# A change to a kernel

A Trainium2 kernel in raw Bass. Each change is traced through the code before it is run; then its result is given, and at the end why.

## The reference

~~~python
import numpy as np
import jax
import jax.numpy as jnp
def _softmax(x, axis=-1):
    return jax.nn.softmax(x, axis=axis)
def _gelu(x):
    return jax.nn.gelu(x, approximate=True)
def _silu(x):
    return jax.nn.silu(x)
def _sigmoid(x):
    return jax.nn.sigmoid(x)
def _layernorm(x, axis=-1, eps=1e-05):
    m = jnp.mean(x, axis=axis, keepdims=True)
    v = jnp.var(x, axis=axis, keepdims=True)
    return (x - m) / jnp.sqrt(v + eps)
def _scatter_add(tgt, idx, src, axis=0):
    return tgt.at[idx].add(src)
def _segment_sum(src, seg, n):
    return jax.ops.segment_sum(src, seg, n)
kernel_name = 'mk_adj_preln_d1_adj_r2_c8da03'
def setup_inputs(seed: int=0):
    np.random.seed(seed)
    _w = jnp.asarray
    def _rec_inputs():
        import jax
        import jax.numpy as jnp
        _gk = jax.random.key(seed)
        x = -0.006082 + 1.001 * jax.random.normal(jax.random.fold_in(_gk, 1), (8192, 64), jnp.float32)
        _a = jax.random.bernoulli(jax.random.fold_in(_gk, 2), 0.000488281, (8192, 8192))
        adj = _a.astype(jnp.int32)
        return (x, adj)
    x, adj = _rec_inputs()
    def _L0_gnn_setup():
        import jax, jax.numpy as jnp
        import numpy as np
        ALPHA = 0.2
        NEG_INF = -9000000000000000.0
        key = jax.random.key(seed)
        k1, k2, k3, k4 = jax.random.split(key, 4)
        N, F_IN, F_OUT = (512, 64, 64)
        h = jax.random.normal(k1, (N, F_IN), dtype=jnp.float32)
        adj = jax.random.randint(k2, (N, N), 0, 2, dtype=jnp.int32)
        lim_W = 1.414 * np.sqrt(6.0 / (F_IN + F_OUT))
        W = jax.random.uniform(k3, (F_IN, F_OUT), minval=-lim_W, maxval=lim_W, dtype=jnp.float32)
        lim_a = 1.414 * np.sqrt(6.0 / (2 * F_OUT + 1))
        a = jax.random.uniform(k4, (2 * F_OUT, 1), minval=-lim_a, maxval=lim_a, dtype=jnp.float32)
        return {'h': h, 'adj': adj, 'W': W, 'a': a}
    _L0_gnn_all = _L0_gnn_setup()
    _L0_gnn_in = {k: v for k, v in _L0_gnn_all.items() if k in ('W', 'a')}
    del _L0_gnn_all
    return {'x': x, 'adj': adj, 'L0_gnn_W': _L0_gnn_in['W'], 'L0_gnn_a': _L0_gnn_in['a']}
def reference(x, adj, L0_gnn_W, L0_gnn_a):
    import jax
    import jax.numpy as jnp
    def _L0_gnn_ref(h, adj, W, a):
        import jax, jax.numpy as jnp
        import numpy as np
        ALPHA = 0.2
        NEG_INF = -9000000000000000.0
        F_OUT = W.shape[1]
        Wh = h @ W
        a1, a2 = (a[:F_OUT, 0], a[F_OUT:, 0])
        e = (Wh @ a1)[:, None] + (Wh @ a2)[None, :]
        e = jax.nn.leaky_relu(e, negative_slope=ALPHA)
        scores = jnp.where(adj > 0, e, jnp.float32(NEG_INF))
        attention = jax.nn.softmax(scores, axis=1)
        h_prime = attention @ Wh
        return jax.nn.elu(h_prime)
    h = jnp.maximum(_layernorm(x, axis=-1), 0.0)
    x = x + _L0_gnn_ref(h, adj, L0_gnn_W, L0_gnn_a)
    return x
_drawn_inputs = setup_inputs
def setup_inputs(seed=0):
    import zlib
    import numpy as np
    out = dict(_drawn_inputs(seed))
    spreads = {}
    factors = {}
    for name, (base, spread) in spreads.items():
        noise = np.random.default_rng([zlib.crc32(name.encode()), seed]).standard_normal(out[name].shape)
        drawn = base * np.exp(spread * noise) if base else spread * noise
        out[name] = jnp.asarray(drawn.astype(out[name].dtype))
    for name, factor in factors.items():
        out[name] = (out[name] * factor).astype(out[name].dtype)
    return out
~~~

## The kernel

This version passes the check below. Parts that the changes do not touch are left out, as marked.

~~~python
from contextlib import ExitStack
import concourse.bass as bass
from concourse import mybir
ALU = mybir.AluOpType
ACT = mybir.ActivationFunctionType
AX = mybir.AxisListType
F32 = mybir.dt.float32
BF16 = mybir.dt.bfloat16
F16 = mybir.dt.float16
I32 = mybir.dt.int32
P = 128
ALPHA = 0.2
EPS = 1e-5
BIG = 2.0 ** 40
TOP = 2.0 ** 15
# ... lines 16 to 22 stand in the diff
    FP = 2 * FE
    JB = N // P
    K = 4
    G = JB // K
    WI = P * K
    E = 2
    WU = E * WI
    UC = 2
    CJ = UC * E * P
    RC = 4
    RU = 4
# ... lines 34 to 41 stand in the diff
            return ctx.enter_context(nc.sbuf_tensor(name, shape, dt))
        def sem(name):
            return ctx.enter_context(nc.semaphore(name))
        adj_ring = sb("adj_ring", [P, RC, K, CJ], I32)
        san = sb("san", [P, RC, K, CJ], BF16)
        srow = sb("srow", [P, N])
        Wh = sb("Wh", [P, JB, FX])
        V = sb("V", [P, JB, 3 * FP], F16)
        rings = sb("rings", [P, 2 * RU + BU, WU], BF16)
# ... lines 51 to 70 stand in the diff
        ext = sb("ext", [P, 3])
        norm2 = sb("norm2", [F, 1])
        ext2 = sb("ext2", [3, 1])
        extd = sb("extd", [3, 3])
        lim = sb("lim", [P, 8])
        uu = sb("uu", [P, 4, JB])
        nt = sb("nt", [P, JB])
        bt = sb("bt", [P, JB])
        yy = sb("yy", [P, JB, 2])
# ... lines 80 to 86 stand in the diff
        parts = sb("parts", [P, K, 2, FE])
        sums = sb("sums", [P, K, FE])
        fixd = sb("fixd", [P, K, FE])
        lone = sb("lone", [P, K])
        rden = sb("rden", [P, K])
        hp = sb("hp", [P, K, F])
        neg = sb("neg", [P, K, F])
        res = sb("res", [P, K, F])
        psum = ctx.enter_context(nc.psum_tensor("psum", [P, 8, 512], F32))
# ... lines 96 to 103 stand in the diff
        s_sum = sem("sum_ready")
        s_nm = sem("minus_mean_ready")
        s_xc = sem("centred")
        s_sq = sem("squares_ready")
# ... lines 108 to 120 stand in the diff
        s_norm = sem("norms_of_W_step")
        s_sq2 = sem("bound_ready")
        s_u = sem("u_written")
        s_us = sem("u_scaled")
        s_small = sem("small_columns_ready")
        s_yy = sem("exponents_ready")
        s_ab = sem("alpha_beta_ready")
        s_umin = sem("umin_ready")
        s_flag = sem("flag_ready")
        s_ab4 = sem("alpha_beta_of_low_parts_ready")
        s_Y = [sem(f"Y_{h}_ready") for h in range(2)]
        s_hi = [sem(f"high_{h}_ready") for h in range(2)]
        s_lo = [sem(f"low_{h}_ready") for h in range(2)]
        s_V = sem("V_negated")
        s_tree = sem("tree_step")
        s_adj = [sem(f"adj_loaded_{s}") for s in range(RC)]
        s_san = [sem(f"chunk_sanitized_{s}") for s in range(RC)]
        s_T = [sem(f"unit_transposed_{u}") for u in range(BU)]
        s_mask = sem("masks_written")
        s_stepA = sem("steps_written_by_ScalarE")
        s_stepV = sem("steps_written_by_VectorE")
        s_up = sem("ups_written")
        s_P = [sem(f"unit_multiplied_{u}") for u in range(RU)]
# ... lines 144 to 151 left out
        s_exp = sem("exp_ready")
        s_res = sem("result_ready")
        s_out = sem("out_stored")
        ONE = 1
        STEPS = 9
# ... lines 157 to 183 stand in the diff
                nc.gpsimd.memset(ident[:, :], 0.0).then_inc(s_id0, 1)
# ... lines 185 to 190 stand in the diff
                pool.wait_ge(s_id0, 2)
# ... lines 192 to 208 stand in the diff
                while w >= 1:
                    pool.wait_ge(s_tree, n)
                    nc.gpsimd.tensor_tensor(tree[:, 0:w, :], tree[:, 0:w, :], tree[:, w:2 * w, :],
                                            ALU.add).then_inc(s_tree, 1)
                    w, n = w // 2, n + 1
                pool.wait_ge(s_ab, 1)
                nc.gpsimd.tensor_scalar(ab[:, :, :, 1], ab[:, :, :, 0], 1.0 / SPLIT, None, ALU.mult).then_inc(s_ab4, 1)
                pool.wait_ge(s_ab4, 1)
                for g in range(G):
                    def after(k):
                        pool.wait_ge(s_fix, ONE + g * STEPS + k)
# ... lines 220 to 222 left out
                    nc.gpsimd.tensor_tensor(acc_v, acc_v, ab[:, g * K:(g + 1) * K].rearrange("p k s h -> p (k s h)")
                                            .unsqueeze(2).to_broadcast([P, 4 * K, FE]), ALU.mult).then_inc(s_fix, 1)
                    after(1)
                    acc_h = acc_sb[:, :, :].rearrange("p k (s h f) -> p (k s) h f", h=2, f=FE)
                    nc.gpsimd.tensor_tensor(parts[:, :, :, :].rearrange("p k s f -> p (k s) f"), acc_h[:, :, 0],
                                            acc_h[:, :, 1], ALU.add).then_inc(s_fix, 1)
                    after(2)
                    nc.gpsimd.tensor_tensor(sums[:, :, :], parts[:, :, 0], parts[:, :, 1], ALU.add).then_inc(s_fix, 1)
# ... lines 231 to 233 left out
                    nc.gpsimd.tensor_tensor(fixd[:, :, :], lone[:, :].unsqueeze(2).to_broadcast([P, K, FE]),
                                            tot[:, :].unsqueeze(1).to_broadcast([P, K, FE]), ALU.mult).then_inc(s_fix, 1)
                    after(5)
                    nc.gpsimd.tensor_tensor(fixd[:, :, :], fixd[:, :, :], sums[:, :, :], ALU.add).then_inc(s_fix, 1)
                    pool.wait_ge(s_rden, g + 1)
                    nc.gpsimd.tensor_tensor(hp[:, :, :], fixd[:, :, 0:F], rden[:, :].unsqueeze(2).to_broadcast([P, K, F]),
                                            ALU.mult).then_inc(s_fix, 1)
                    after(7)
                    nc.gpsimd.tensor_scalar(neg[:, :, :], hp[:, :, :], 0.0, None, ALU.min).then_inc(s_neg, 1)
                    nc.gpsimd.tensor_scalar(hp[:, :, :], hp[:, :, :], 0.0, -1.0, ALU.max, ALU.add).then_inc(s_fix, 1)
                    after(8)
                    pool.wait_ge(s_xg, 16 * g + 16)
                    nc.gpsimd.tensor_tensor(hp[:, :, :], hp[:, :, :], xg[:, :, :], ALU.add).then_inc(s_fix, 1)
# ... lines 247 to 250 left out
                    nc.gpsimd.tensor_tensor(res[:, :, :], hp[:, :, :], neg[:, :, :], ALU.add).then_inc(s_res, 1)
                    pool.wait_ge(s_res, g + 1)
                    pool.dma_start(out_v[g], res[:, :, :]).then_inc(s_out, 16)
                pool.wait_ge(s_out, 16 * G)
            @block.scalar
            def _(act):
# ... lines 257 to 304 stand in the diff
                        act.wait_ge(s_up, m * BU + u + 1)
                        act.wait_ge(s_adj[s], 16 * m + 16)
                        act.wait_ge(s_T[UC * s + UC - 1], ONE + m)
                        nc.scalar.activation(san[:, s], adj_ring[:, s], ACT.Relu).then_inc(s_san[s], 1)
                        for e in range(E):
                            last = nc.scalar.activation(step[:, u, e * WI:(e + 1) * WI], srow[:, bass.ds(g * WI, WI)],
                                                        ACT.Relu, bias=bt[:, bass.ds(q * BU * E + u * E + e, 1)],
                                                        scale=BIG)
                        last.then_inc(s_stepA, 1)
                def copy_sums(g):
                    act.wait_ge(s_group, g + 1)
                    act.wait_ge(s_fix, ONE + g * STEPS)
                    nc.scalar.activation(tot[:, 0:F], total_ps, ACT.Copy).then_inc(s_tot, 1)
                    for k in range(K):
                        nc.scalar.activation(acc_sb[:, k], acc[k], ACT.Copy).then_inc(s_evac, 1)
                    act.wait_ge(s_evac, K + (g + 1) * K)
                    act.wait_ge(s_tot, g + 1)
                    act.sem_inc(s_accsb, 1)
# ... lines 323 to 336 stand in the diff
                    prepare((g + 1) * QG + 1, g + 1, 1)
                    prepare((g + 1) * QG + 2, g + 1, 2)
                    exp_part(g)
                    prepare((g + 1) * QG + 3, g + 1, 3)
                copy_sums(G - 1)
                exp_part(G - 1)
            @block.vector
# ... lines 344 to 382 stand in the diff
                dve.wait_ge(s_ext, 2)
                nc.vector.tensor_scalar(ext[:, 1:2], ext[:, 1:2], -1.0, None, ALU.mult).then_inc(s_ext, 1)
                dve.wait_ge(s_extp, 1)
                nc.vector.tensor_reduce(ext2[:, 0:1], psum[0:3, 0, 0:P], AX.X, ALU.max).then_inc(s_ext, 1)
                dve.wait_ge(s_ext, 4)
                nc.vector.tensor_scalar(extd[:, :], ident[0:3, 0:3], ext2[:, 0:1], None, ALU.mult).then_inc(s_ext, 1)
                dve.wait_ge(s_extp, 2)
                nc.vector.tensor_copy(lim[:, 0:3], psum[:, 0, P:P + 3]).then_inc(s_ext, 1)
                dve.wait_ge(s_ext, 6)
                nc.vector.tensor_scalar(lim[:, 3:4], lim[:, 0:1], -1.0, None, ALU.mult)
                nc.vector.tensor_scalar(lim[:, 4:5], lim[:, 0:1], -ALPHA, None, ALU.mult)
# ... lines 394 to 399 stand in the diff
                nc.vector.tensor_scalar(yy[:, :, 1], yy[:, :, 0], -1.0, 0.0, ALU.mult, ALU.min).then_inc(s_ext, 1)
# ... lines 401 to 466 stand in the diff
                    masks(g + 1, 2, QG - 2)
                invert(G - 1)
            @block.tensor
# ... lines 470 to 514 stand in the diff
                    pe.wait_ge(s_mask, m * BU + u + 1)
                    for e in range(E):
                        for k in range(K):
                            c = (u % UC) * E + e
                            b = e * K + k
                            last = nc.tensor.transpose(adjT[u % RU][:, b * P:(b + 1) * P],
# ... lines 521 to 526 stand in the diff
                        for k in range(K):
                            b = e * K + k
                            nc.tensor.matmul(acc[k][:, FP:2 * FP], mask[:, u % RU, b * P:(b + 1) * P],
                                             v[:, 2 * FP:3 * FP], start=False, stop=False, skip_group_check=True)
                            last = nc.tensor.matmul(acc[k], up[:, u % RU, b * P:(b + 1) * P], v[:, 0:2 * FP],
                                                    start=False, stop=False, skip_group_check=True)
                    last.then_inc(s_P[u % RU], 1)
                def body(m, q, last=False):
                    for u in range(BU):
                        if u + LEAD < BU:
                            transpose_unit(m, u + LEAD)
                        elif not last:
                            transpose_unit(m + 1, u + LEAD - BU)
                        multiply_unit(m, u, q)
                def open_group(g):
                    for k in range(K):
                        pe.wait_ge(s_evac, g * K + k + 1)
# ... lines 544 to 557 stand in the diff
                        body(g * QG + q, q)
                    close_group()
                open_group(G - 1)
                with pe.Fori(0, QG - 1) as q:
                    body((G - 1) * QG + q, q)
                body(G * QG - 1, QG - 1, last=True)
                close_group()
        A = adj_ring[:, :, :, :].rearrange("p s k j -> p (s k j)")
        score = flat
        trow = srow
# ... lines 568 to 594 left out
        with nc.Block() as general:
            @general.sync
            def _(sp):
                with sp.If(needed(sp)):
                    sp.sem_inc(g_out, ONE)
                    with sp.Fori(0, JB) as i:
                        sp.wait_ge(g_read, ONE + i)
                        sp.dma_start(A, adj[bass.ds(i * P, P), :]).then_inc(g_adj, 16)
                        sp.wait_ge(g_res, ONE + i)
                        sp.dma_start(xt, x[bass.ds(i * P, P), :]).then_inc(g_x, 16)
            @general.scalar
            def _(act):
                with act.If(needed(act)):
# ... lines 608 to 610 left out
                    with act.Fori(0, JB) as i:
                        act.wait_ge(g_dve, i * DSTEPS + 6)
                        for r in range(NR):
                            nc.scalar.activation(score[:, r * Q:(r + 1) * Q], score[:, r * Q:(r + 1) * Q], ACT.Exp,
                                                 bias=rowmax).then_inc(g_prob, 1)
# ... lines 616 to 624 left out
            def _(dve):
                with dve.If(needed(dve)):
# ... lines 627 to 635 left out
                    with dve.Fori(0, JB) as i:
# ... lines 637 to 664 left out
                        nc.vector.tensor_scalar(hpt, hpt, 0.0, -1.0, ALU.max, ALU.add).then_inc(g_fin, 1)
                        dve.wait_ge(g_fin, 2 * i + 1)
                        nc.vector.tensor_tensor(hpt, hpt, negt, ALU.add).then_inc(g_fin, 1)
                        dve.wait_ge(g_fin, 2 * i + 2)
                        dve.wait_ge(g_x, 16 * i + 16)
                        dve.wait_ge(g_out, ONE + 16 * i)
                        nc.vector.tensor_tensor(rest, hpt, xt, ALU.add).then_inc(g_res, 1)
            @general.tensor
            def _(pe):
                with pe.If(needed(pe)):
                    for r in range(NR):
                        if r >= 2:
                            pe.wait_ge(g_even if r % 2 == 0 else g_odd, r // 2)
                        for j in range(RR):
                            jb = r * RR + j
                            last = nc.tensor.transpose(half[r % 2][:, j // 4, (j % 4) * P:(j % 4 + 1) * P],
                                                       Wh[:, jb, F + 1:FX].to_broadcast([P, P]), ident[:, :])
                        last.then_inc(g_round, 1)
                    pe.wait_ge(g_even, 4)
                    pe.wait_ge(g_odd, 2)
                    with pe.Fori(0, JB) as i:
                        pe.wait_ge(g_res, ONE + i)
                        for r in range(NR):
                            pe.wait_ge(g_prob, i * NR + r + 1)
                            if r >= 2:
                                pe.wait_ge(g_even if r % 2 == 0 else g_odd, (4 if r % 2 == 0 else 2) + 2 * i + r // 2)
                            for j in range(RR):
                                jb = r * RR + j
                                last = nc.tensor.transpose(half[r % 2][:, j // 4, (j % 4) * P:(j % 4 + 1) * P],
                                                           score[:, jb * P:(jb + 1) * P], ident[:, :])
                            last.then_inc(g_round, 1)
                        pe.wait_ge(g_even, 4 + 2 * i + 2)
                        pe.wait_ge(g_odd, 2 + 2 * i + 2)
                        for jb in range(JB):
                            last = nc.tensor.matmul(acc1, probT[:, jb * P:(jb + 1) * P], Wh1[:, jb, :],
                                                    start=jb == 0, stop=jb == JB - 1)
                        last.then_inc(g_acc, 1)
_INS = ["x", "adj", "L0_gnn_W", "L0_gnn_a"]
def kernel(**inputs):
    import numpy as np
    import concourse.bacc as bacc
    from concourse.bass_utils import run_bass_kernel_spmd
    nc = bacc.Bacc("TRN2", target_bir_lowering=False, num_devices=1)
    arrays, args = {}, []
    for name in _INS:
        v = np.ascontiguousarray(inputs[name])
# ... lines 711 to 716 stand in the diff
~~~

## The check

Each version is built for the chip and then run in the instruction-level simulator with its race detector on. The run must end, and the outputs must be finite and agree with the reference within bounds. A version can fail by a data race, a semaphore race, a deadlock, NaN or inf, wrong values, a read of memory that it has not written, or a refusal by the build. The simulator fills memory that was never written with NaN and refuses most reads of bytes that still belong to an earlier tile.

## Change 1, to the kernel above

~~~diff
--- before.py
+++ after.py
@@ -16,7 +16,7 @@
 LEAST = 2.0 ** -14
 SPLIT = 2.0 ** 11
 MASKED = -4.5e16
-def build_gat(nc, x, adj, W, a, out):
+def build_gat(nc, x, adj, W, a, out, s_nodes):
     N, F = x.shape
     FE = F + 1
     FX = F + 2
@@ -34,8 +34,11 @@
     BU = RC * UC
     QG = JB // (BU * E)
     LEAD = RU - 1
-    LNP = 2
-    assert JB % (BU * E) == 0 and JB % K == 0 and BU % RU == 0 and 2 * F <= P
+    NR = 4
+    RR = JB // NR
+    PR = RR // 2
+    HP = PR // 2
+    assert JB % (BU * E) == 0 and JB % K == 0 and BU % RU == 0 and 2 * F == P and QG == NR and HP % 2 == 0
     ctx = ExitStack()
     with ctx:
         def sb(name, shape, dt=F32):
@@ -51,20 +54,18 @@
         mask = rings[:, 0:RU]
         up = rings[:, RU:2 * RU]
         step = rings[:, 2 * RU:2 * RU + BU]
-        hT = V[0:F, :, :].rearrange("p j v -> p (j v)")[:, 0:2 * N].bitcast(F32)
         flat = rings[:, :, :].rearrange("p r w -> p (r w)").bitcast(F32)
         xh = flat[:, 0:JB * F].rearrange("p (r f) -> p r f", f=F)
         sq = san[:, :, :, :].rearrange("p s k j -> p (s k j)").bitcast(F32).rearrange("p (r f) -> p r f", f=F)
-        NR = 4
-        RR = JB // NR
-        Y = flat[:, 0:4 * RR * FE].rearrange("p (b h r f) -> p b h r f", b=2, h=2, f=FE)
+        hT = V[:, :, :].rearrange("p j v -> p (j v)")[:, 0:2 * (JB // 2) * P].bitcast(F32)
         ident = sb("ident", [P, P])
         identb = sb("identb", [P, P], BF16)
         ones = sb("ones", [P, P])
         zerob = sb("zerob", [P, 2 * FP], BF16)
-        WT = sb("WT", [F, F])
+        W2 = sb("W2", [P, F])
+        WT = sb("WT", [F, P])
         WT2 = sb("WT2", [F, F])
-        Wx = sb("Wx", [F, FX])
+        Wx = sb("Wx", [P, 2 * FX])
         a_sb = sb("a_sb", [F, 2])
         eps = sb("eps", [P, 1])
         stat = sb("stat", [P, 5, JB])
@@ -80,7 +81,10 @@
         ab = sb("ab", [P, JB, 2, 2])
         umin = sb("umin", [P, 1])
         flag = sb("flag", [P, 1], I32)
-        tree = sb("tree", [P, JB // 2, F])
+        YT = sb("YT", [P, 2 * RR * FE])
+        Y = YT[:, :].rearrange("p (h r f) -> p h r f", h=2, f=FE)
+        tree = YT[:, 0:JB // 2 * F].rearrange("p (j f) -> p j f", f=F)
+        sT = sb("sT", [JB, P])
         tot = sb("tot", [P, FE])
         acc_sb = sb("acc_sb", [P, K, 2 * FP])
         xg = sb("xg", [P, K, F])
@@ -96,8 +100,10 @@
         adjT = [psum[:, s, :].bitcast(BF16) for s in range(RU)]
         acc = [psum[:, 4 + k, 0:2 * FP] for k in range(K)]
         total_ps = psum[:, 4, 2 * FP:2 * FP + F]
+        hT_ps = [psum[:, 0:2, :], psum[:, 2:4, :]]
+        Wh_ps = [psum[:, 4:6, :], psum[:, 6:8, :]]
         half = [psum[:, 0:4, :], psum[:, 4:8, :]]
-        s_x = [sem(f"x_loaded_{b}") for b in range(LNP)]
+        s_x = [sem(f"x_loaded_{b}") for b in range(NR)]
         s_w = sem("weights_loaded")
         s_id0 = sem("identity_cleared")
         s_const = sem("constants_made")
@@ -108,13 +114,19 @@
         s_var = sem("variance_ready")
         s_std = sem("deviation_ready")
         s_rstd = sem("reciprocal_ready")
-        s_h = sem("h_ready")
+        s_Wcopy = sem("W_copied")
+        s_hT = sem("hT_in_psum")
+        s_hTc = sem("hT_copied")
+        s_Wh = sem("Wh_in_psum")
+        s_Whc = sem("Wh_copied")
+        s_sTp = sem("s_transposed")
+        s_sT = sem("s_transposed_copied")
+        s_snode = sem("s_stored")
+        s_srow0 = sem("s_of_the_first_group_on_all_partitions")
+        s_srow = sem("s_of_the_others_on_all_partitions")
         s_wp = sem("weight_product")
         s_wt = sem("weight_transposed")
         s_wx = sem("weights_extended")
-        s_round = sem("round_in_psum")
-        s_even = sem("even_round_copied")
-        s_odd = sem("odd_round_copied")
         s_ext = sem("extrema_step")
         s_extp = sem("extrema_product")
         s_lim = sem("limits_ready")
@@ -157,27 +169,32 @@
         adj_v = adj.rearrange("(g k p) j -> g p k j", p=P, k=K)
         x_v = x.rearrange("(g k p) f -> g p k f", p=P, k=K)
         out_v = out.rearrange("(g k p) f -> g p k f", p=P, k=K)
-        RB = JB // LNP
-        def hT_round(r):
-            dst = hT.rearrange("f (p j) -> f j p", p=P)[:, r * RR:(r + 1) * RR, :]
-            return dst, half[r % 2][0:F].rearrange("f b (j p) -> f (b j) p", p=P)
-        def Wh_round(r):
-            dst = Wh[:, r * RR:(r + 1) * RR, :].rearrange("p (b j) f -> p b (j f)", b=4)
-            return dst, half[r % 2][:, :, 0:RR // 4 * FX]
-        def srow_round(r):
-            return srow[:, r * RR * P:(r + 1) * RR * P].rearrange("q (b w) -> q b w", b=4), half[r % 2]
+        def pair(c):
+            return hT[:, c * P:(c + 1) * P]
         with nc.Block() as block:
             @block.sync
             def _(sp):
-                xs = x.rearrange("(p r) f -> p r f", p=P)
-                for b in range(LNP):
-                    sp.dma_start(xh[:, b * RB:(b + 1) * RB, :], xs[:, b * RB:(b + 1) * RB, :]).then_inc(s_x[b], 16)
-                with sp.Fori(0, G) as g:
+                xs = x.rearrange("(r p) f -> p r f", p=P)
+                with nc.allow_non_contiguous_dma(reason="rows of x, 256 bytes each"):
+                    for b in range(NR):
+                        sp.dma_start(xh[:, b * RR:(b + 1) * RR, :], xs[:, b * RR:(b + 1) * RR, :])\
+                            .then_inc(s_x[b], 16)
+                def load(g, q):
+                    for s in range(RC):
+                        sp.wait_ge(s_san[s], ONE + g * QG + q)
+                        sp.dma_start(adj_ring[:, s], adj_v[g, :, :, bass.ds((q * RC + s) * CJ, CJ)])\
+                            .then_inc(s_adj[s], 16)
+                load(0, 0)
+                sp.wait_ge(s_sT, 1)
+                sp.dma_start(s_nodes.rearrange("(j p) -> j p", p=P), sT[:, :]).then_inc(s_snode, 16)
+                sp.wait_ge(s_snode, 16)
+                for c, done in ((slice(0, WI), s_srow0), (slice(WI, N), s_srow)):
+                    sp.dma_start(srow[:, c], s_nodes[c].partition_broadcast(P)).then_inc(done, 16)
+                with sp.Fori(1, QG) as q:
+                    load(0, q)
+                with sp.Fori(1, G) as g:
                     with sp.Fori(0, QG) as q:
-                        for s in range(RC):
-                            sp.wait_ge(s_san[s], ONE + g * QG + q)
-                            sp.dma_start(adj_ring[:, s], adj_v[g, :, :, bass.ds((q * RC + s) * CJ, CJ)])\
-                                .then_inc(s_adj[s], 16)
+                        load(g, q)
             @block.gpsimd
             def _(pool):
                 pool.sem_inc(s_fix, ONE)
@@ -185,6 +202,7 @@
                 nc.gpsimd.memset(identb[:, :], 0.0).then_inc(s_id0, 1)
                 nc.gpsimd.memset(ones[:, :], 1.0).then_inc(s_const, 1)
                 nc.gpsimd.memset(zerob[:, :], 0.0).then_inc(s_const, 1)
+                nc.gpsimd.memset(Wx[:, :], 0.0).then_inc(s_const, 1)
                 nc.gpsimd.memset(eps[:, :], EPS).then_inc(s_const, 1)
                 nc.gpsimd.memset(tot[:, F:FE], float(N)).then_inc(s_const, 1)
                 nc.gpsimd.memset(ext[:, 2:3], 0.0).then_inc(s_const, 1)
@@ -192,17 +210,23 @@
                 for m in (ident, identb):
                     nc.gpsimd.affine_select(out=m[:, :], in_=m[:, :], compare_op=ALU.not_equal, fill=1.0, base=0,
                                             pattern=[[-1, P]], channel_multiplier=1).then_inc(s_const, 1)
+                pool.wait_ge(s_const, 8)
+                pool.wait_ge(s_w, 48)
+                nc.gpsimd.tensor_copy(Wx[0:F, 0:F], W2[0:F, :]).then_inc(s_Wcopy, 1)
+                nc.gpsimd.tensor_copy(Wx[F:P, FX:FX + F], W2[F:P, :]).then_inc(s_Wcopy, 1)
                 pool.wait_ge(s_us, 1)
-                for r in (1, 3):
+                for r in range(NR):
                     b = slice(r * RR, (r + 1) * RR)
-                    if r == 3:
-                        for h in range(2):
-                            pool.wait_ge(s_lo[h], r - 1)
                     for h in range(2):
-                        nc.gpsimd.tensor_tensor(Y[:, 1, h, :, 0:F], Wh[:, b, 0:F],
-                                                uu[:, 2 + h, b].unsqueeze(2).to_broadcast([P, RR, F]),
-                                                ALU.mult)
-                        nc.gpsimd.tensor_copy(Y[:, 1, h, :, F], uu[:, 2 + h, b]).then_inc(s_Y[1], 1)
+                        if r == 0 and h == 0:
+                            continue
+                        if r:
+                            pool.wait_ge(s_lo[h], r)
+                        nc.gpsimd.tensor_tensor(Y[:, h, :, 0:F], Wh[:, b, 0:F],
+                                                uu[:, 2 + h, b].unsqueeze(2).to_broadcast([P, RR, F]), ALU.mult)
+                        nc.gpsimd.tensor_copy(Y[:, h, :, F], uu[:, 2 + h, b]).then_inc(s_Y[h], 1)
+                for h in range(2):
+                    pool.wait_ge(s_lo[h], NR)
                 nc.gpsimd.tensor_tensor(tree[:, :, :], Wh[:, 0:JB // 2, 0:F], Wh[:, JB // 2:JB, 0:F],
                                         ALU.add).then_inc(s_tree, 1)
                 w, n = JB // 4, 1
@@ -257,48 +281,57 @@
                 for v in s_san:
                     act.sem_inc(v, ONE)
                 act.sem_inc(s_evac, K)
-                act.dma_start(Wx[:, 0:F], W).then_inc(s_w, 16)
+                for h in range(2):
+                    act.dma_start(W2[h * F:(h + 1) * F, :], W).then_inc(s_w, 16)
                 with nc.allow_non_contiguous_dma(reason="128 numbers"):
                     act.dma_start(a_sb[:, :], a.rearrange("(c f) o -> f (c o)", c=2)).then_inc(s_w, 16)
-                act.wait_ge(s_wp, 1)
-                nc.scalar.activation(WT[:, :], psum[0:F, 7, 0:F], ACT.Copy).then_inc(s_wt, 1)
-                act.wait_ge(s_wp, 2)
-                nc.scalar.activation(Wx[:, F:FX], psum[0:F, 7, F:FX], ACT.Copy).then_inc(s_wx, 1)
-                for b in range(LNP):
-                    r = slice(b * RB, (b + 1) * RB)
+                def squares(b):
+                    r = slice(b * RR, (b + 1) * RR)
                     act.wait_ge(s_xc, b + 1)
                     nc.scalar.activation(sq[:, r], xh[:, r], ACT.Square).then_inc(s_sq, 1)
-                act.wait_ge(s_const, 7)
-                for b in range(LNP):
-                    r = slice(b * RB, (b + 1) * RB)
+                def copy_hT(b):
+                    act.wait_ge(s_hT, b + 1)
+                    nc.scalar.activation(hT[:, b * PR * P:(b + 1) * PR * P].rearrange("p (b w) -> p b w", b=2),
+                                         hT_ps[b % 2], ACT.Relu).then_inc(s_hTc, 1)
+                def deviation(b):
+                    r = slice(b * RR, (b + 1) * RR)
                     act.wait_ge(s_var, b + 1)
                     nc.scalar.activation(stat[:, 3, r], stat[:, 2, r], ACT.Sqrt, bias=eps[:, :],
                                          scale=1.0 / F).then_inc(s_std, 1)
+                act.wait_ge(s_wp, 1)
+                nc.scalar.activation(WT[:, :], psum[0:F, 7, 0:P], ACT.Copy).then_inc(s_wt, 1)
+                squares(0)
+                act.wait_ge(s_wp, 2)
+                act.wait_ge(s_Wcopy, 2)
+                nc.scalar.activation(Wx[0:F, F:FX], psum[0:F, 7, P:P + 2], ACT.Copy).then_inc(s_wx, 1)
+                nc.scalar.activation(Wx[F:P, FX + F:2 * FX], psum[F:P, 7, P:P + 2], ACT.Copy).then_inc(s_wx, 1)
+                copy_hT(0)
+                act.wait_ge(s_const, 8)
+                for b in range(1, NR):
+                    squares(b)
+                    deviation(b - 1)
+                    copy_hT(b)
+                deviation(NR - 1)
                 act.wait_ge(s_norm, 2)
                 nc.scalar.activation(ext[0:F, 2:3], norm2[:, :], ACT.Sqrt, scale=float(F)).then_inc(s_sq2, 1)
-                for r in (1, 3):
-                    act.wait_ge(s_round, r + 1)
-                    nc.scalar.activation(*hT_round(r), ACT.Copy).then_inc(s_odd, 1)
-                for r in (1, 3):
-                    act.wait_ge(s_round, NR + r + 1)
-                    nc.scalar.activation(*Wh_round(r), ACT.Copy).then_inc(s_odd, 1)
+                act.wait_ge(s_sTp, 1)
+                nc.scalar.activation(sT[:, :], psum[0:JB, 1, 0:P], ACT.Copy).then_inc(s_sT, 1)
                 act.wait_ge(s_lim, 1)
                 t_all = Wh[:, :, F + 1]
                 nc.scalar.activation(uu[:, 0], t_all, ACT.Exp, bias=lim[:, 3:4]).then_inc(s_u, 1)
                 nc.scalar.activation(uu[:, 1], t_all, ACT.Exp, bias=lim[:, 4:5], scale=ALPHA).then_inc(s_u, 1)
                 nc.scalar.activation(bt[:, :], t_all, ACT.Copy, scale=BIG).then_inc(s_small, 1)
+                def high_parts(r):
+                    b = slice(r * RR, (r + 1) * RR)
+                    for h in range(2):
+                        act.wait_ge(s_Y[h], r + 1)
+                        nc.scalar.activation(V[:, b, 2 * h * FP:2 * h * FP + FE], Y[:, h], ACT.Copy,
+                                             scale=1.0 / SPLIT).then_inc(s_hi[h], 1)
+                high_parts(0)
                 act.wait_ge(s_yy, 2)
                 nc.scalar.activation(ab[:, :, :, 0], yy[:, :, :], ACT.Exp).then_inc(s_ab, 1)
-                nc.scalar.activation(umin[:, :], lim[:, 1:2], ACT.Exp, bias=lim[:, 3:4], scale=-1.0).then_inc(s_umin, 1)
-                for r in range(NR):
-                    for h in range(2):
-                        b = slice(r * RR, (r + 1) * RR)
-                        act.wait_ge(s_Y[r % 2], r // 2 * 2 + h + 1)
-                        nc.scalar.activation(V[:, b, 2 * h * FP:2 * h * FP + FE], Y[:, r % 2, h], ACT.Copy,
-                                             scale=1.0 / SPLIT).then_inc(s_hi[h], 1)
-                    if r % 2:
-                        act.wait_ge(s_round, 2 * NR + r + 1)
-                        nc.scalar.activation(*srow_round(r), ACT.Copy).then_inc(s_odd, 1)
+                nc.scalar.activation(umin[:, :], lim[:, 1:2], ACT.Exp, bias=lim[:, 3:4], scale=-1.0)\
+                    .then_inc(s_umin, 1)
                 def prepare(m, g, q):
                     for s in range(RC):
                         u = UC * s
@@ -323,14 +356,15 @@
                 def exp_part(g):
                     act.wait_ge(s_neg, g + 1)
                     nc.scalar.activation(neg[:, :, :], neg[:, :, :], ACT.Exp).then_inc(s_exp, 1)
-                act.wait_ge(s_even, 6)
-                act.wait_ge(s_odd, 6)
-                act.wait_ge(s_var, LNP)
+                act.wait_ge(s_var, NR)
                 act.wait_ge(s_small, 1)
-                act.wait_ge(s_lo[0], NR)
-                act.wait_ge(s_lo[1], NR)
-                with act.Fori(0, QG) as q:
+                act.wait_ge(s_hT, NR)
+                act.wait_ge(s_srow0, 16)
+                for q in range(QG):
                     prepare(q, 0, q)
+                    if q + 1 < NR:
+                        high_parts(q + 1)
+                act.wait_ge(s_srow, 16)
                 with act.Fori(0, G - 1) as g:
                     prepare((g + 1) * QG, g + 1, 0)
                     copy_sums(g)
@@ -344,39 +378,48 @@
             def _(dve):
                 dve.sem_inc(s_mask, RU)
                 dve.sem_inc(s_up, BU)
-                dve.wait_ge(s_wt, 1)
-                nc.vector.tensor_tensor(WT2[:, :], WT[:, :], WT[:, :], ALU.mult).then_inc(s_norm, 1)
-                dve.wait_ge(s_norm, 1)
-                nc.vector.reduce_sum(norm2[:, :], WT2[:, :], axis=AX.X).then_inc(s_norm, 1)
-                for b in range(LNP):
-                    r = slice(b * RB, (b + 1) * RB)
+                def centre(b):
+                    r = slice(b * RR, (b + 1) * RR)
                     dve.wait_ge(s_x[b], 16)
                     nc.vector.reduce_sum(stat[:, 0, r], xh[:, r], axis=AX.X).then_inc(s_sum, 1)
                     dve.wait_ge(s_sum, b + 1)
                     nc.vector.tensor_scalar(stat[:, 1, r], stat[:, 0, r], -1.0 / F, None, ALU.mult).then_inc(s_nm, 1)
                     dve.wait_ge(s_nm, b + 1)
-                    nc.vector.tensor_tensor(xh[:, r], xh[:, r], stat[:, 1, r].unsqueeze(2).to_broadcast([P, RB, F]),
+                    nc.vector.tensor_tensor(xh[:, r], xh[:, r], stat[:, 1, r].unsqueeze(2).to_broadcast([P, RR, F]),
                                             ALU.add).then_inc(s_xc, 1)
-                for b in range(LNP):
-                    r = slice(b * RB, (b + 1) * RB)
+                def variance(b):
+                    r = slice(b * RR, (b + 1) * RR)
                     dve.wait_ge(s_sq, b + 1)
                     nc.vector.reduce_sum(stat[:, 2, r], sq[:, r], axis=AX.X).then_inc(s_var, 1)
-                for b in range(LNP):
-                    r = slice(b * RB, (b + 1) * RB)
+                def copy_Wh(b):
+                    r = slice(b * RR, (b + 1) * RR)
                     dve.wait_ge(s_std, b + 1)
                     nc.vector.reciprocal(stat[:, 4, r], stat[:, 3, r]).then_inc(s_rstd, 1)
                     dve.wait_ge(s_rstd, b + 1)
-                    nc.vector.scalar_tensor_tensor(out=xh[:, r], in0=xh[:, r], scalar=0.0,
-                                                   in1=stat[:, 4, r].unsqueeze(2).to_broadcast([P, RB, F]),
-                                                   op0=ALU.max, op1=ALU.mult).then_inc(s_h, 1)
-                for r in (0, 2):
-                    dve.wait_ge(s_round, r + 1)
-                    nc.vector.tensor_copy(*hT_round(r)).then_inc(s_even, 1)
-                for r in (0, 2):
-                    dve.wait_ge(s_round, NR + r + 1)
-                    nc.vector.tensor_copy(*Wh_round(r)).then_inc(s_even, 1)
-                dve.wait_ge(s_even, 4)
-                dve.wait_ge(s_odd, 4)
+                    for i in range(2):
+                        r = slice(b * RR + i * 2 * HP, b * RR + (i + 1) * 2 * HP)
+                        dve.wait_ge(s_Wh, 2 * b + i + 1)
+                        nc.vector.tensor_tensor(Wh[:, r, :].rearrange("p (b j) f -> p b j f", b=2),
+                                                Wh_ps[i][:, :, 0:HP * FX].rearrange("p b (j f) -> p b j f", f=FX),
+                                                stat[:, 4, r].rearrange("p (b j) -> p b j", b=2).unsqueeze(3)
+                                                .to_broadcast([P, 2, HP, FX]), ALU.mult).then_inc(s_Whc, 1)
+                centre(0)
+                centre(1)
+                variance(0)
+                centre(2)
+                variance(1)
+                copy_Wh(0)
+                centre(3)
+                variance(2)
+                copy_Wh(1)
+                variance(3)
+                dve.wait_ge(s_wt, 1)
+                nc.vector.tensor_tensor(WT2[:, :], WT[:, 0:F], WT[:, 0:F], ALU.mult).then_inc(s_norm, 1)
+                dve.wait_ge(s_norm, 1)
+                nc.vector.reduce_sum(norm2[:, :], WT2[:, :], axis=AX.X).then_inc(s_norm, 1)
+                copy_Wh(2)
+                copy_Wh(3)
+                dve.wait_ge(s_Whc, 2 * NR)
                 t_all = Wh[:, :, F + 1]
                 nc.vector.tensor_reduce(ext[:, 0:1], t_all, AX.X, ALU.max).then_inc(s_ext, 1)
                 nc.vector.tensor_reduce(ext[:, 1:2], t_all, AX.X, ALU.min).then_inc(s_ext, 1)
@@ -394,6 +437,25 @@
                 nc.vector.tensor_scalar(lim[:, 5:6], lim[:, 2:3], 1.0, 1.0 / (TOP * SPLIT), ALU.max, ALU.mult).then_inc(s_lim, 1)
                 dve.wait_ge(s_lim, 1)
                 nc.vector.reciprocal(lim[:, 6:7], lim[:, 5:6]).then_inc(s_lim, 1)
+                dve.wait_ge(s_u, 2)
+                dve.wait_ge(s_lim, 2)
+                nc.vector.tensor_scalar(uu[:, 2:4], uu[:, 0:2], lim[:, 6:7], None, ALU.mult).then_inc(s_us, 1)
+                dve.wait_ge(s_us, 1)
+                r = slice(0, RR)
+                nc.vector.tensor_tensor(Y[:, 0, :, 0:F], Wh[:, r, 0:F],
+                                        uu[:, 2, r].unsqueeze(2).to_broadcast([P, RR, F]), ALU.mult)
+                nc.vector.tensor_copy(Y[:, 0, :, F], uu[:, 2, r]).then_inc(s_Y[0], 1)
+                def low_parts(r):
+                    b = slice(r * RR, (r + 1) * RR)
+                    for h in range(2):
+                        o = 2 * h * FP
+                        dve.wait_ge(s_hi[h], r + 1)
+                        nc.vector.scalar_tensor_tensor(out=V[:, b, o + FE:o + FP], in0=V[:, b, o:o + FE],
+                                                       scalar=-SPLIT, in1=Y[:, h], op0=ALU.mult, op1=ALU.add)\
+                            .then_inc(s_lo[h], 1)
+                    dve.wait_ge(s_lo[1], r + 1)
+                    nc.vector.tensor_scalar(V[:, b, FP:2 * FP], V[:, b, 2 * FP:3 * FP], -1.0, None,
+                                            ALU.mult).then_inc(s_V, 1)
                 s_all = Wh[:, :, F]
                 nc.vector.tensor_scalar(yy[:, :, 0], s_all, lim[:, 0:1], 1 - ALPHA, ALU.add, ALU.mult).then_inc(s_yy, 1)
                 dve.wait_ge(s_yy, 1)
@@ -401,66 +463,46 @@
                 dve.wait_ge(s_ext, 7)
                 nc.vector.tensor_scalar(yy[:, :, 0], yy[:, :, 0], 0.0, None, ALU.min).then_inc(s_yy, 1)
                 nc.vector.tensor_scalar(nt[:, :], Wh[:, :, F + 1], -1.0, None, ALU.mult).then_inc(s_ext, 1)
-                dve.wait_ge(s_u, 2)
-                dve.wait_ge(s_lim, 2)
-                nc.vector.tensor_scalar(uu[:, 2:4], uu[:, 0:2], lim[:, 6:7], None, ALU.mult).then_inc(s_us, 1)
-                dve.wait_ge(s_us, 1)
-                for r in range(NR):
-                    b = slice(r * RR, (r + 1) * RR)
-                    if r % 2 == 0:
-                        if r:
-                            for h in range(2):
-                                dve.wait_ge(s_lo[h], r - 1)
-                        for h in range(2):
-                            nc.vector.tensor_tensor(Y[:, 0, h, :, 0:F], Wh[:, b, 0:F],
-                                                    uu[:, 2 + h, b].unsqueeze(2).to_broadcast([P, RR, F]), ALU.mult)
-                            nc.vector.tensor_copy(Y[:, 0, h, :, F], uu[:, 2 + h, b]).then_inc(s_Y[0], 1)
-                    for h in range(2):
-                        o = 2 * h * FP
-                        dve.wait_ge(s_hi[h], r + 1)
-                        nc.vector.scalar_tensor_tensor(out=V[:, b, o + FE:o + FP], in0=V[:, b, o:o + FE], scalar=-SPLIT,
-                                                       in1=Y[:, r % 2, h], op0=ALU.mult, op1=ALU.add)\
-                            .then_inc(s_lo[h], 1)
-                    dve.wait_ge(s_lo[1], r + 1)
-                    nc.vector.tensor_scalar(V[:, b, FP:2 * FP], V[:, b, 2 * FP:3 * FP], -1.0, None,
-                                            ALU.mult).then_inc(s_V, 1)
-                    if r % 2 == 0:
-                        dve.wait_ge(s_round, 2 * NR + r + 1)
-                        nc.vector.tensor_copy(*srow_round(r)).then_inc(s_even, 1)
+                low_parts(0)
                 dve.wait_ge(s_umin, 1)
                 nc.vector.tensor_scalar(flag[:, :], umin[:, :], lim[:, 6:7], LEAST * SPLIT, ALU.mult, ALU.is_lt)\
                     .then_inc(s_flag, 1)
-                dve.wait_ge(s_even, 6)
-                dve.wait_ge(s_odd, 6)
+                dve.wait_ge(s_srow0, 16)
                 dve.wait_ge(s_ext, 8)
-                dve.wait_ge(s_V, NR)
+                dve.wait_ge(s_hT, NR)
                 def take_up(m, u):
                     dve.wait_ge(s_mask, RU + m * BU + u + 1)
                     dve.wait_ge(s_stepV if u % 2 else s_stepA, m * (BU // 2) + u // 2 + 1)
                     nc.vector.tensor_tensor(up[:, u % RU], mask[:, u % RU], step[:, u], ALU.min).then_inc(s_up, 1)
+                def mask_unit(m, g, q, u):
+                    dve.wait_ge(s_T[u], ONE + m + 1)
+                    dve.wait_ge(s_P[u % RU], ONE + m * (BU // RU) + u // RU)
+                    nc.vector.tensor_scalar(mask[:, u % RU], adjT[u % RU], 0.0, None, ALU.is_gt).then_inc(s_mask, 1)
+                    if u % 2:
+                        dve.wait_ge(s_up, m * BU + u + 1)
+                        for e in range(E):
+                            last = nc.vector.tensor_scalar(step[:, u, e * WI:(e + 1) * WI],
+                                                           srow[:, bass.ds(g * WI, WI)],
+                                                           nt[:, bass.ds(q * BU * E + u * E + e, 1)], None,
+                                                           ALU.is_ge)
+                        last.then_inc(s_stepV, 1)
+                    if u:
+                        take_up(m, u - 1)
                 def masks(g, first, bodies):
                     with dve.Fori(first, first + bodies) as q:
-                        m = g * QG + q
                         for u in range(BU):
-                            dve.wait_ge(s_T[u], ONE + m + 1)
-                            dve.wait_ge(s_P[u % RU], ONE + m * (BU // RU) + u // RU)
-                            nc.vector.tensor_scalar(mask[:, u % RU], adjT[u % RU], 0.0, None, ALU.is_gt)\
-                                .then_inc(s_mask, 1)
-                            if u % 2:
-                                dve.wait_ge(s_up, m * BU + u + 1)
-                                for e in range(E):
-                                    last = nc.vector.tensor_scalar(step[:, u, e * WI:(e + 1) * WI],
-                                                                   srow[:, bass.ds(g * WI, WI)],
-                                                                   nt[:, bass.ds(q * BU * E + u * E + e, 1)], None,
-                                                                   ALU.is_ge)
-                                last.then_inc(s_stepV, 1)
-                            if u:
-                                take_up(m, u - 1)
-                        take_up(m, BU - 1)
+                            mask_unit(g * QG + q, g, q, u)
+                        take_up(g * QG + q, BU - 1)
                 def invert(g):
                     dve.wait_ge(s_fix, ONE + g * STEPS + 6)
                     nc.vector.reciprocal(rden[:, :], fixd[:, :, F]).then_inc(s_rden, 1)
-                masks(0, 0, QG)
+                for q in range(QG):
+                    for u in range(BU):
+                        mask_unit(q, 0, q, u)
+                        if u == BU // 2 and q + 1 < NR:
+                            low_parts(q + 1)
+                    take_up(q, BU - 1)
+                dve.wait_ge(s_srow, 16)
                 with dve.Fori(0, G - 1) as g:
                     masks(g + 1, 0, 2)
                     invert(g)
@@ -470,45 +512,43 @@
             def _(pe):
                 for v in s_T + s_P:
                     pe.sem_inc(v, ONE)
-                pe.wait_ge(s_w, 32)
-                pe.wait_ge(s_const, 7)
-                nc.tensor.transpose(psum[0:F, 7, 0:F], Wx[:, 0:F], ident[0:F, 0:F]).then_inc(s_wp, 1)
+                pe.wait_ge(s_w, 48)
+                pe.wait_ge(s_const, 8)
+                nc.tensor.transpose(psum[0:F, 7, 0:P], W2[:, :], ident[:, :]).then_inc(s_wp, 1)
                 pe.wait_ge(s_wt, 1)
-                nc.tensor.matmul(psum[0:F, 7, F:FX], WT[:, :], a_sb[:, :], start=True, stop=True).then_inc(s_wp, 1)
-                for r in range(NR):
-                    pe.wait_ge(s_h, r * RR // RB + 1)
-                    if r == 1:
-                        pe.wait_ge(s_wx, 1)
-                    if r >= 2:
-                        pe.wait_ge(s_even if r % 2 == 0 else s_odd, r // 2)
-                    for j in range(RR):
-                        last = nc.tensor.transpose(half[r % 2][0:F, j // 4, (j % 4) * P:(j % 4 + 1) * P],
-                                                   xh[:, r * RR + j, :], ident[:, :])
-                    last.then_inc(s_round, 1)
-                pe.wait_ge(s_even, 2)
-                pe.wait_ge(s_odd, 2)
-                for r in range(NR):
-                    if r >= 2:
-                        pe.wait_ge(s_even if r % 2 == 0 else s_odd, 2 + r // 2)
-                    for j in range(RR):
-                        jb = r * RR + j
-                        last = nc.tensor.matmul(half[r % 2][:, j // 4, (j % 4) * FX:(j % 4 + 1) * FX],
-                                                hT[:, jb * P:(jb + 1) * P], Wx[:, :], start=True, stop=True)
-                    last.then_inc(s_round, 1)
+                nc.tensor.matmul(psum[:, 7, P:P + 2], WT[:, :], a_sb[:, :], start=True, stop=True).then_inc(s_wp, 1)
+                def transpose_round(b):
+                    pe.wait_ge(s_xc, b + 1)
+                    if b >= 2:
+                        pe.wait_ge(s_hTc, b - 1)
+                    for c in range(PR):
+                        r = 2 * (b * PR + c)
+                        last = nc.tensor.transpose(hT_ps[b % 2][:, c // 4, (c % 4) * P:(c % 4 + 1) * P],
+                                                   xh[:, r:r + 2, :].rearrange("p r f -> p (r f)"), ident[:, :])
+                    last.then_inc(s_hT, 1)
+                def Wh_half_rounds(b):
+                    pe.wait_ge(s_hTc, b + 1)
+                    for i in range(2):
+                        if b:
+                            pe.wait_ge(s_Whc, 2 * b + i - 1)
+                        for c in range(HP):
+                            last = nc.tensor.matmul(Wh_ps[i][:, c // (HP // 2), (c % (HP // 2)) * 2 * FX:
+                                                             (c % (HP // 2) + 1) * 2 * FX],
+                                                    pair(b * PR + i * HP + c), Wx[:, :], start=True, stop=True)
+                        last.then_inc(s_Wh, 1)
+                transpose_round(0)
+                pe.wait_ge(s_wx, 2)
+                for b in range(NR):
+                    if b + 1 < NR:
+                        transpose_round(b + 1)
+                    Wh_half_rounds(b)
+                pe.wait_ge(s_Whc, 2 * NR)
+                nc.tensor.transpose(psum[0:JB, 1, 0:P], Wh[:, :, F], ident[:, :]).then_inc(s_sTp, 1)
                 pe.wait_ge(s_ext, 3)
                 pe.wait_ge(s_sq2, 1)
                 nc.tensor.transpose(psum[0:3, 0, 0:P], ext[:, :], ident[:, :]).then_inc(s_extp, 1)
                 pe.wait_ge(s_ext, 5)
                 nc.tensor.matmul(psum[:, 0, P:P + 3], ones[0:3, :], extd[:, :], start=True, stop=True).then_inc(s_extp, 1)
-                pe.wait_ge(s_lim, 1)
-                for r in range(NR):
-                    if r >= 2:
-                        pe.wait_ge(s_even if r % 2 == 0 else s_odd, 4 + r // 2)
-                    for j in range(RR):
-                        jb = r * RR + j
-                        last = nc.tensor.transpose(half[r % 2][:, j // 4, (j % 4) * P:(j % 4 + 1) * P],
-                                                   Wh[:, jb, F:F + 1].to_broadcast([P, P]), ident[:, :])
-                    last.then_inc(s_round, 1)
                 def transpose_unit(m, u):
                     if u % UC == 0:
                         pe.wait_ge(s_san[u // UC], ONE + m + 1)
@@ -521,6 +561,8 @@
                                                        san[:, u // UC, k, c * P:(c + 1) * P], identb[:, :])
                     last.then_inc(s_T[u], 1)
                 def multiply_unit(m, u, q):
+                    if u == 0:
+                        pe.wait_ge(s_V, q + 1)
                     pe.wait_ge(s_up, BU + m * BU + u + 1)
                     for e in range(E):
                         v = V[:, bass.ds(q * BU * E + u * E + e, 1), :].rearrange("p o v -> p (o v)")
@@ -544,14 +586,13 @@
                         nc.tensor.matmul(acc[k], identb[:, :], zerob[:, :], start=True, stop=False,
                                          skip_group_check=True)
                 def close_group():
+                    pe.wait_ge(s_tree, 6)
                     nc.tensor.matmul(total_ps, ones[:, :], tree[:, 0, :], start=False, stop=True,
                                      skip_group_check=True).then_inc(s_group, 1)
-                pe.wait_ge(s_even, 6)
-                pe.wait_ge(s_odd, 6)
+                pe.wait_ge(s_lim, 1)
+                pe.wait_ge(s_sT, 1)
                 for u in range(LEAD):
                     transpose_unit(0, u)
-                pe.wait_ge(s_V, NR)
-                pe.wait_ge(s_tree, 6)
                 with pe.Fori(0, G - 1) as g:
                     open_group(g)
                     with pe.Fori(0, QG) as q:
@@ -711,6 +752,7 @@
         arrays[f"in_{name}"] = v
         args.append(nc.dram_tensor(f"in_{name}", v.shape, mybir.dt.from_np(v.dtype), kind="ExternalInput").ap())
     y = nc.dram_tensor("out_y", arrays["in_x"].shape, F32, kind="ExternalOutput").ap()
-    build_gat(nc, *args, y)
+    s_nodes = nc.dram_tensor("s_nodes", [arrays["in_x"].shape[0]], F32, kind="Internal").ap()
+    build_gat(nc, *args, y, s_nodes)
     r = run_bass_kernel_spmd(nc, [arrays], core_ids=[0])
     return r.results[0]["out_y"]
~~~

### Trace

1. The diff, in order.
- `build_gat` gains `s_nodes`, a DRAM tensor. With JB=64, NR=4, RR=16, PR=8, HP=4.
- Aliases: `hT` now sits in V on 128 partitions. `W2` is new, and `WT` and `Wx` are wider. `YT` holds Y and tree. `sT` is new.
- PSUM: `hT_ps` uses banks 0-1 and 2-3, `Wh_ps` uses banks 4-5 and 6-7. New semaphores replace `s_h` and the rounds.
- SP: x is loaded as four row-block chunks. s goes out to DRAM and comes back broadcast into `srow` in two parts. Group 0's loads are split off.
- Pool: zeroes Wx, copies W2, makes most of Y, then the tree.
- ScalarE: squares, hT copies, deviations, sT and `high_parts`, with group 0 unrolled.
- VectorE: centre, variance, `copy_Wh`, the first Y, `low_parts` inside group 0.
- PE: paired transposes, block-diagonal matmuls, `s_V` waited per q, `s_tree` in `close_group`.
- Host: `s_nodes` is made as Internal.

2. Does every byte fit? Large tiles: adj_ring 32768, san 16384, srow 32768, Wh 16896, V 49920, rings 32768, in all 181504. Small tiles: 29328, of which YT 8320, acc_sb 4160, Wx 528, WT 512, sT 512. The total is 210832. The Trainium skill gives about 208 KiB usable, leaving about 2000. The few odd-sized tiles cannot round up by that much. It fits.

3. Weights. `s_const` receives ones, zerob, Wx, eps, tot, ext and two selects: 8, matching every wait of 8. `s_w` receives three DMAs, 48. The transpose of W2 [128,64] gives [64,128] in bank 7, and `matmul(psum[:, 7, P:P + 2], WT, a_sb)` puts W·a on both partition halves. ScalarE writes the two corner slices after `s_Wcopy` 2, and Pool's copies follow its memset by `s_const` 8. The off-diagonal blocks stay zero. PE waits for `s_wx` 2 before any write to bank 7 by Wh_ps[1], so ScalarE's reads of bank 7 are over.

4. Geometry. Pair c of round b transposes rows r=2(8b+c) and r+1, so partitions 0-63 hold block r and 64-127 block r+1. Eight transposes fill two banks, and `copy_hT` moves 1024 columns. hT ends at 4096 fp32 = 8192 fp16, inside V's 24960. Matmul c of half i goes to bank c//2, columns (c%2)*132, so 264 per bank. `copy_Wh` reads HP*FX=264 into blocks 16b+8i to 16b+8i+7: the same blocks. Relu before multiplying by the positive reciprocal deviation equals the old max-then-scale. The multiply has one PSUM input, which VectorE allows.

5. Does the preamble lock? PE order: T0, T1, W0, T2, W1, T3, W2, W3.
- VectorE: c0, c1, v0, c2, v1, W0, c3, v2, W1, v3, norms, W2, W3.
- ScalarE: sq0, corners, h0, sq1, d0, h1, sq2, d1, h2, sq3, d2, h3, d3.
- v0 needs sq0, which needs c0. `copy_Wh(0)` needs d0, which needs v0. T2 needs `s_hTc` 1. W1 needs `s_Whc` 1 then 2, from `copy_Wh(0)`. sq3 follows h2, which needs T2, which needs c2. v3 needs sq3. W3 needs `s_Whc` 5 then 6, from `copy_Wh(2)`, which needs d2. Nothing refers forward.

6. PSUM overlap. T(b) waits `s_hTc` ≥ b-1, so the copy of round b-2 is out. W(b,i) waits 2b+i-1: for b=1,i=0 that is 1, the copy of (0,0). Afterwards the s transpose uses bank 1, whose last reader h2 is covered because W3 waited `s_hTc` 4. ScalarE reads bank 1 while PE goes to bank 0, a different bank. `transpose_unit(0,0)` reuses bank 0 after `s_lim` 1, which follows VectorE's wait on `s_ext` 6. Bank 1 is reused after `s_sT` 1. Banks 4-7 follow `s_Whc` 8. No collision.

7. srow. sT is written by ScalarE, `s_sT` 1, then stored; `sp.wait_ge(s_snode, 16)` precedes both reads, as the Trainium skill's DMA page demands for a DMA reading what an earlier DMA wrote. Columns 0-511 serve g=0 (`s_srow0`) and the rest serve g≥1 (`s_srow`). Each has its own semaphore and one increment of 16, and both ScalarE and VectorE wait for each. `(j p) -> j p` gives node order jb*128+p, which agrees with `x` loaded as `(r p)`.

8. Can V be written while hT is read? `high_parts(0)` needs `s_Y[0]` 1, then `s_us`, `s_lim`, and the `s_Whc` 8 wait. All Wh matmuls are over.

9. Aliases in rings and san. xh fills slots 0-7 (mask, up). VectorE waits `s_hT` 4 before masks, and the squares are covered by `s_sq`. Step slots 8-15 have no other user now before the general path. sq in san is read until `s_var` 4, which ScalarE waits for.

10. Y with one buffer per h. Pool skips (0,0), which VectorE writes and signals. For r≥1 Pool waits `s_lo[h]` ≥ r, raised after `s_hi[h]` r, so both readers are done. Increment 2 of `s_Y[0]` therefore cannot precede increment 1. The final waits of 4 precede tree, which uses 2048 of YT's 2080 columns. The tree gives 1+5=6, matching `s_tree` 6.

11. Group 0 loop: could `low_parts(q + 1)` at u=4 stall it? q=0: `mask_unit(0,..,4)` needs unit 0 multiplied, which needs `s_V` 1, made before the loop, and `s_up` 9 from `take_up(0)` at u=1. Then `s_hi` 2 needs ScalarE past `prepare(0)`, free of the current masks, and `s_Y` 2, needing `s_lo` 1. q=2: `prepare(2)` needs ups and transposes of m=1, finished by VectorE's entry to q=2, and adj loads released by `s_san`. PE's `s_V` 3 was made in q=1 at u=4. q=3 adds no part. PE reads V blocks 16q to 16q+15 while blocks 16(q+1) onward are written, so they are disjoint.

12. Removed waits: `s_even`/`s_odd` 6 guarded srow and the banks, now step 6 and step 7. `pe.wait_ge(s_V, NR)` became per-q. `s_tree` moved to its only PE reader. The hand-off of `s_ab` to Pool comes before group 0 on ScalarE, so there is no cycle. VectorE's `s_ext` counts stay 7 and 8. The general path's left-out lines are not visible; `half`, NR and RR still exist for it.

13. Weighing: no fault stands. The riskiest new access is Pool's refill of Y while V is built during group 0; `pool.wait_ge(s_lo[h], r)` closes it, and PE's side is closed by `pe.wait_ge(s_V, q + 1)`. The forecast is a pass, with small doubt over space and unseen lines.

Verdict before the run: it passes the check (chance of passing: 83 in 100).

### Result

The version passed the check.

## Why change 1 passed

A near version failed with a semaphore race:

~~~text
SemaphoreRace: Activation (I-726) waits for semaphore $122 s_spread_over_partitions >= 16, which can be met by SP (I-67) (incremented it to 16) and also by SP (I-70) (incremented it to 64): on hardware the wait may pass after either.
~~~

From that version to this one:

~~~diff
--- before.py
+++ after.py
@@ -123,5 +123,6 @@
         s_sT = sem("s_transposed_copied")
         s_snode = sem("s_stored")
-        s_srow = sem("s_spread_over_partitions")
+        s_srow0 = sem("s_of_the_first_group_on_all_partitions")
+        s_srow = sem("s_of_the_others_on_all_partitions")
         s_wp = sem("weight_product")
         s_wt = sem("weight_transposed")
@@ -188,7 +189,6 @@
                 sp.dma_start(s_nodes.rearrange("(j p) -> j p", p=P), sT[:, :]).then_inc(s_snode, 16)
                 sp.wait_ge(s_snode, 16)
-                for r in range(NR):
-                    c = slice(r * RR * P, (r + 1) * RR * P)
-                    sp.dma_start(srow[:, c], s_nodes[c].partition_broadcast(P)).then_inc(s_srow, 16)
+                for c, done in ((slice(0, WI), s_srow0), (slice(WI, N), s_srow)):
+                    sp.dma_start(srow[:, c], s_nodes[c].partition_broadcast(P)).then_inc(done, 16)
                 with sp.Fori(1, QG) as q:
                     load(0, q)
@@ -360,10 +360,10 @@
                 act.wait_ge(s_small, 1)
                 act.wait_ge(s_hT, NR)
-                act.wait_ge(s_srow, 16)
+                act.wait_ge(s_srow0, 16)
                 for q in range(QG):
                     prepare(q, 0, q)
                     if q + 1 < NR:
                         high_parts(q + 1)
-                act.wait_ge(s_srow, 16 * NR)
+                act.wait_ge(s_srow, 16)
                 with act.Fori(0, G - 1) as g:
                     prepare((g + 1) * QG, g + 1, 0)
@@ -468,5 +468,5 @@
                 nc.vector.tensor_scalar(flag[:, :], umin[:, :], lim[:, 6:7], LEAST * SPLIT, ALU.mult, ALU.is_lt)\
                     .then_inc(s_flag, 1)
-                dve.wait_ge(s_srow, 16)
+                dve.wait_ge(s_srow0, 16)
                 dve.wait_ge(s_ext, 8)
                 dve.wait_ge(s_hT, NR)
@@ -503,5 +503,5 @@
                             low_parts(q + 1)
                     take_up(q, BU - 1)
-                dve.wait_ge(s_srow, 16 * NR)
+                dve.wait_ge(s_srow, 16)
                 with dve.Fori(0, G - 1) as g:
                     masks(g + 1, 0, 2)
~~~

The easiest place to break is the return of s through DRAM into `srow`: it arrives in two DMAs, and its readers need one part early and the rest later. SP first waits `sp.wait_ge(s_snode, 16)`, so both reads follow the store. Then `for c, done in ((slice(0, WI), s_srow0), (slice(WI, N), s_srow))` gives each DMA its own semaphore, raised once by 16. Group 0 reads only columns 0 to 511, after `s_srow0` 16. Later groups read after `s_srow` 16, on both ScalarE and VectorE.

The near version had NR=4 DMAs all raising `s_srow`, up to 64, while readers waited for 16 before group 0. Its message names that wait, met by SP (I-67) at 16 or by SP (I-70) at 64. Nothing tied the first 16 counts to the first DMA's columns.

The deciding rule is in the message and in the Trainium skill's DMA page. A DMA's semaphore counts up to 16 engine completions, completion is not FIFO per issuing engine, and DMAs in flight on one semaphore can fill each other's count. By that rule the near version could read stale `srow` on a chip; not run. The separate semaphores remove both ambiguous waits, the group 0 one in each reader.

The trace in hindsight. The forecast was right. Step 7 decided it: it names the two parts, their separate semaphores, "one increment of 16" each, and the waits on both ScalarE and VectorE. Recounted: the space total is 210832 bytes with about 2000 left, `s_const` reaches 8, `s_tree` 6, each Wh bank holds 264 columns, and W3 waits for `s_Whc` 5 then 6. Step 13 ranked the refill of Y as riskiest, while the near version failed at the `srow` hand-off, which step 7 had closed. The pass settles the doubt about space for the build. Step 12's remark on the general path rests on left-out lines.

To carry over. When a load is split so that a reader can start on the first part, check that the early wait is on a semaphore that only that part's DMA raises, or whose other increments are ordered after that wait or after that DMA's increment; a threshold of 16 on a semaphore shared by DMAs in flight does not name the first one.
